# A change to a kernel

A Trainium2 kernel in raw Bass. Each change is traced through the code before it is run; then its result is given, and at the end why.

## The inputs

From the reference program:

~~~python
kernel_name = 'mk_flamingo_gated_d2_seqx_r4_0f6c3f'
~~~

The reference program's inputs, by name, type and shape:

~~~text
x: float32 [4, 1024, 256]
ctx_1024: float32 [4, 77, 256]
g_xattn: float32 [2]
g_ffn: float32 [2]
L0_xattn_wq: float32 [256, 256]
L0_xattn_bq: float32 [256]
L0_xattn_wk: float32 [256, 256]
L0_xattn_bk: float32 [256]
L0_xattn_wv: float32 [256, 256]
L0_xattn_bv: float32 [256]
L0_xattn_wo: float32 [256, 256]
L0_xattn_bo: float32 [256]
L0_ffn_w1_w: float32 [1024, 256]
L0_ffn_w1_s: float32 [1024]
L0_ffn_w2_w: float32 [1024, 256]
L0_ffn_w2_s: float32 [1024]
L0_ffn_h1_w: float32 [1024, 1024]
L0_ffn_h1_s: float32 [1024]
L0_ffn_h2_w: float32 [1024, 1024]
L0_ffn_h2_s: float32 [1024]
L0_ffn_w3_w: float32 [256, 1024]
L0_ffn_w3_s: float32 [256]
L1_xattn_ln_scale: float32 [256]
L1_xattn_ln_bias: float32 [256]
L1_xattn_Wq: float32 [256, 512]
L1_xattn_Wkv: float32 [256, 1024]
L1_xattn_Wo: float32 [512, 256]
L1_ffn_Wq: float32 [256, 512]
L1_ffn_Wkv: float32 [256, 1024]
L1_ffn_Ws: float32 [256, 8]
L1_ffn_Wo: float32 [8, 64, 256]
L1_ffn_bo: float32 [8, 256]
~~~

## The kernel

This version passes the check below. Parts that the changes do not touch are left out, as marked.

~~~python
from contextlib import ExitStack, contextmanager
import concourse.bass as bass
from concourse import mybir
F32 = mybir.dt.float32
F32R = mybir.dt.float32r
I32 = mybir.dt.int32
ALU = mybir.AluOpType
ACT = mybir.ActivationFunctionType
AX = mybir.AxisListType
P = 128
D = 256
DC = D // P
TOK = 128
PAIR = 2 * TOK
# ... lines 15 to 19 left out
    def sem(name):
        made.append(nc.alloc_semaphore(name=f"{tag}_{name}"))
        return made[-1]
# ... lines 23 to 27 left out
        self.eng, self.sem, self.n = eng, sem, 0
# ... lines 29 to 58 left out
def cross_attention(nc, ident, gate, x_src, x_dst, ctxT, wqT, wkT, wvT, woT, bias, ln2, H, tag):
    B, _, S = ctxT.shape
    HD = wqT.shape[1]
    dh = HD // H
    C = HD // P
    HC = H // C
    G = H // 4
    S2 = S + S % 2
    SCALE = float(dh) ** -0.5
# ... lines 68 to 78 left out
    with semaphores(nc, tag) as sem, ExitStack() as ctx:
        def sb(name, shape, dt=F32):
            return ctx.enter_context(nc.sbuf_tensor(f"{tag}_{name}", shape, dt))
# ... lines 82 to 103 left out
        mv = sb("mv", [P, 2, 2, 2])
        rs = sb("rs", [P, 2, 4, 2])
        xn = sb("xn", [P, 2, 2, D])
        xt = sb("xt", [P, DC, PAIR])
# ... lines 108 to 120 left out
        ps_t = ctx.enter_context(nc.psum_tensor(f"{tag}_ps_t", [P, 2, 512], F32))
        ps_o = ctx.enter_context(nc.psum_tensor(f"{tag}_ps_o", [P, C, PAIR], F32))
        ps_m = ctx.enter_context(nc.psum_tensor(f"{tag}_ps_m", [P, 512 * max(1, C // 2)], F32))
# ... lines 124 to 128 left out
        s_small = sem("small")
# ... lines 130 to 134 left out
        w_hi, w_lo, s_qb = sem("w_hi"), sem("w_lo"), sem("qb")
        stat, root_done, ln1, ln2_done = (sem(n) for n in ("stat", "root", "ln1", "ln2_done"))
# ... lines 137 to 163 left out
        def _(sp):
# ... lines 165 to 172 left out
            small = []
# ... lines 174 to 213 left out
        def _(pe):
            def k_proj(b, t):
                pe.wait_ge(s_ctx, 16 * b + 16)
                for c in range(C):
                    for k in range(DC):
                        mm = pe.matmul(ps_m[:, c * S:(c + 1) * S], wk[:, k, c * P:(c + 1) * P], cx[:, k, :],
                                       start=k == 0, stop=k == DC - 1)
                mm.then_inc(e_k, 1)
            def v_proj():
                for k in range(DC):
                    mm = pe.matmul(ps_m[0:S, 0:HD], cx[:, k, :], wv[:, k, :], start=k == 0, stop=k == DC - 1)
                mm.then_inc(e_v, 1)
            def x_transpose(n, par):
                pe.wait_ge(ln_done, n + 1)
                for c in range(DC):
                    for t in range(2):
                        at = c * PAIR + t * TOK
                        mm = pe.transpose(ps_m[:, at:at + TOK], xn[:, par, t, c * P:(c + 1) * P], ident[:, :])
                mm.then_inc(e_xt, 1)
            def q_proj(n):
                pe.wait_ge(xt_hi, n + 1)
                pe.wait_ge(xt_lo, n + 1)
                for c in range(C):
                    i = 0
                    for k in range(DC):
                        for w, a in split_passes(wq, xt_part):
                            mm = pe.matmul(ps_m[:, c * PAIR:(c + 1) * PAIR], w[:, k, c * P:(c + 1) * P],
                                           a[:, k, :], start=i == 0, stop=i == 3 * DC - 1)
                            i += 1
                mm.then_inc(e_q, 1)
            def scores(n, t, T):
                par = (t // 2) % 2
                cols = slice((t % 2) * TOK, (t % 2) * TOK + TOK)
# ... lines 247 to 278 left out
            def r_transpose(n):
                pe.wait_ge(r_wide, 2 * n + 2)
                for c in range(C):
                    for t in range(2):
                        at = c * PAIR + t * TOK
# ... lines 284 to 382 left out
        def _(act):
            own = Own(act, own_a)
            def x_parts(n):
# ... lines 386 to 388 left out
                for c in range(DC):
                    src = ps_m[:, c * PAIR:(c + 1) * PAIR]
                    if ln2:
                        ins = act.activation(xt[:, c, :], src, ACT.Identity, bias=ln_sb[:, 1, c:c + 1],
                                             scale=ln_sb[:, 0, c:c + 1])
# ... lines 394 to 400 left out
            def q_parts(n, par):
# ... lines 402 to 404 left out
                for c in range(C):
                    src = ps_m[:, c * PAIR:(c + 1) * PAIR]
# ... lines 407 to 413 left out
            def k_parts(b):
# ... lines 415 to 418 left out
                for c in range(C):
                    src = ps_m[:, c * S:(c + 1) * S]
# ... lines 421 to 505 left out
        def _(pool):
# ... lines 507 to 513 left out
            def root(n, par):
                pool.wait_ge(stat, n + 1)
                at = slice(0, 2) if ln2 else slice(par, par + 1)
                newton(own, pool, rs[:, at, 1, :], rs[:, at, 2, :], rs[:, at, 3, :])
                pool.sem_inc(root_done, 1)
# ... lines 519 to 615 left out
        def _(dve):
            own = Own(dve, own_v)
            def ln_stats(n, par, at, times, second=True):
                dve.wait_ge(x_in[at], 16 * times)
                second = second and ln2
                sources = [(x[:, at, :, :], par)]
                if second:
                    dve.wait_ge(ln1, n)
                    sources.append((xn[:, 1 - par, :, :], 1 - par))
                if not (isinstance(n, int) and n < 2):
                    dve.wait_ge(ln_done, n - 1)
                for i, (src, _) in enumerate(sources):
                    for t in range(2):
                        own.link(dve.bn_stats(stats[:, 2 * i + t, :], src[:, t, :]))
                own.wait()
                for i, (_, q) in enumerate(sources):
                    for t in range(2):
                        own.link(dve.bn_aggr(mv[:, q, t, :], stats[:, 2 * i + t, :]))
                own.wait()
                q = slice(0, 2) if second else slice(par, par + 1)
                rsqrt_guess(own, dve, mv[:, q, :, 1], rs[:, q, 0, :], rs[:, q, 1, :], rs[:, q, 2, :])
                dve.tensor_scalar(rs[:, q, 2, :].bitcast(I32), rs[:, q, 2, :].bitcast(I32), -1, RSQRT_MAGIC,
                                  ALU.mult, ALU.add).then_inc(stat, 1)
            def layer_norm(n, par, src, done):
                for t in range(2):
                    ins = dve.tensor_scalar(xn[:, par, t, :], src[:, t, :], mv[:, par, t, 0:1],
                                            rs[:, par, 2, t:t + 1], ALU.subtract, ALU.mult)
                ins.then_inc(done, 1)
# ... lines 644 to 678 left out
            def prob_lo(T, par, t, half):
                for g in range(G // 2 * half, G // 2 * (half + 1)):
                    dve.wait_ge(t_hi, G * T + g + 1)
                    cols = slice(t * TOK, (t + 1) * TOK)
# ... lines 683 to 699 left out
            def residual(n, at, times):
# ... lines 701 to 705 left out
                src = ps_m[:, 0:2 * D].rearrange("p (t d) -> p t d", t=2)
# ... lines 707 to 786 left out
class FfnWeights:
# ... lines 788 to 790 left out
        self.src = []
        self.at = {}
# ... lines 793 to 799 left out
        self.cols = col
        assert col == WCH * len(self.src)
    def chunk(self, w, name, k, a, b):
        at, width = self.at[name]
        return w[:, at + k * width + a:at + k * width + b]
def feed_forward(nc, ident, gate, x_src, x_dst, fw, w, scales, s3, exact, tag):
    BT = 4
    BLK = BT * TOK
    NB = x_src.shape[0] // BLK
    HC = fw.K["h1"]
# ... lines 810 to 814 left out
    U = 2 * HC
    with semaphores(nc, tag) as sem, ExitStack() as ctx:
        def sb(name, shape, dt=F32):
            return ctx.enter_context(nc.sbuf_tensor(f"{tag}_{name}", shape, dt))
        x = sb("x", [P, XR, BT, D])
        stats = sb("stats", [P, BT, 6])
        mv = sb("mv", [P, BT, 2])
        rs = sb("rs", [P, 4, BT])
        xn = sb("xn", [P, BT, D])
        xt = sb("xt", [P, DC, BLK]) if exact else None
# ... lines 825 to 835 left out
        stat, ln, e_xt, xt_raw, xt_hi, xt_lo = (sem(n) for n in ("stat", "ln", "pe_xt", "xt_raw", "s_xt_hi", "s_xt_lo"))
# ... lines 837 to 870 left out
        def _(pe):
            def x_transpose(b):
                pe.wait_ge(ln, b + 1)
                for c in range(DC):
                    for t in range(BT):
                        mm = pe.transpose(ps_x[:, c, t * TOK:(t + 1) * TOK], xn[:, t, c * P:(c + 1) * P], ident[:, :])
                mm.then_inc(e_xt, 1)
# ... lines 878 to 889 left out
            def body(b, u_, i_, first):
# ... lines 891 to 900 left out
                for u in range(U):
# ... lines 902 to 905 left out
                    if u < HC:
                        ready = (lambda k: ((a_hi if exact else a_raw, HC * b + k + 1), (a_lo, HC * b + k + 1)))
                        product(ps[:, u % 4, :], "h1", u, ha, ready if u == 0 else None).then_inc(e_u, 1)
                    else:
                        ready = (lambda k: ((u_hi if exact else u_raw, U * b + k + 1), (u_lo, U * b + k + 1)))
# ... lines 911 to 928 left out
        def _(act):
# ... lines 930 to 945 left out
            def body(b, u_, i_, first):
                for j in range(HC):
# ... lines 948 to 950 left out
                    act.activation(silu[:, j % 2, :], ps[:, 2 * (j % 2), :], ACT.Silu,
                                   scale=scales[:, 0, j:j + 1]).then_inc(a_silu, 1)
# ... lines 953 to 955 left out
                for u in range(U):
                    act.wait_ge(e_u, U * b + u + 1)
                    dst = (hb if u < HC else ha)[0][:, u % HC, :]
                    scale = scales[:, 2 + u // HC, u % HC:u % HC + 1]
# ... lines 960 to 972 left out
        def _(pool):
            own = Own(pool, own_p)
            def layer_norm(b, at):
                pool.wait_ge(stat, b + 1)
                if not (isinstance(b, int) and b == 0):
                    pool.wait_ge(e_xt, b)
                newton(own, pool, rs[:, 1, :], rs[:, 2, :], rs[:, 3, :])
                for t in range(BT):
                    ins = pool.tensor_scalar(xn[:, t, :], x[:, at, t, :], mv[:, t, 0:1], rs[:, 2, t:t + 1],
                                             ALU.subtract, ALU.mult)
                ins.then_inc(ln, 1)
            def x_low(b):
                if exact:
                    pool.wait_ge(xt_hi, b + 1)
                    pool.tensor_tensor(xt_part[1][:, :, :], xt[:, :, :], xt_part[0][:, :, :],
                                       ALU.subtract).then_inc(xt_lo, 1)
# ... lines 989 to 996 left out
        def _(dve):
            own = Own(dve, own_v)
            def ln_stats(b, at, times):
                dve.wait_ge(x_in[at], 16 * times)
                if not (isinstance(b, int) and b == 0):
                    dve.wait_ge(ln, b)
                for t in range(BT):
                    own.link(dve.bn_stats(stats[:, t, :], x[:, at, t, :]))
                own.wait()
                for t in range(BT):
                    own.link(dve.bn_aggr(mv[:, t, :], stats[:, t, :]))
                own.wait()
                rsqrt_guess(own, dve, mv[:, :, 1], rs[:, 0, :], rs[:, 1, :], rs[:, 2, :])
                dve.tensor_scalar(rs[:, 2, :].bitcast(I32), rs[:, 2, :].bitcast(I32), -1, RSQRT_MAGIC,
                                  ALU.mult, ALU.add).then_inc(stat, 1)
            def a_low(b, j):
                if exact:
                    dve.wait_ge(a_hi, HC * b + j + 1)
                    dve.tensor_tensor(ha[1][:, j, :], raw[:, j % 2, :], ha[0][:, j, :],
                                      ALU.subtract).then_inc(a_lo, 1)
            ln_stats(0, 0, 1)
            def body(b, u_, i, first):
                for j in range(HC):
# ... lines 1020 to 1024 left out
                    dve.scalar_tensor_tensor(out=dst, in0=ps[:, 2 * (j % 2) + 1, :], scalar=scales[:, 1, j:j + 1],
                                             in1=silu[:, j % 2, :], op0=ALU.mult, op1=ALU.mult).then_inc(a_raw, 1)
# ... lines 1027 to 1029 left out
                for u in range(U):
                    if exact:
# ... lines 1032 to 1034 left out
                        dve.tensor_tensor(dst, raw[:, u % 2, :], hi, ALU.subtract).then_inc(u_lo, 1)
                    if u == HC // 2:
                        ln_stats(b + 1, 1 - u_, i + 1 if u_ == 0 else i + 2)
                for half in range(2):
# ... lines 1039 to 1043 left out
                    dve.scalar_tensor_tensor(out=x[:, u_, t, :], in0=y[:, half, :, :], scalar=gate, in1=x[:, u_, t, :],
                                             op0=ALU.mult, op1=ALU.add).then_inc(d_y, 1)
            own.clear()
            blocks(dve, body, own)
def self_attention(nc, ident, gate, x_src, x_dst, wq_src, wk_src, wv_src, ws_src, wo_src, bo_src, B, H, topk):
    N = x_src.shape[0] // B
    NT = N // TOK
# ... lines 1051 to 1053 left out
    CP = H // 2
    PT_ = NT // 2
    SLOTS = H * NT
    UNITS = SLOTS // 2
    PS = 2 * NT
    SCALE = float(dh) ** -0.5
# ... lines 1060 to 1079 left out
    M = len(items)
    READS_ACT = ("k", "q", "v", "x", "g", "h")
    READS_DVE = ("k", "q", "v", "r", "o")
    ln_at = {1: 0, 8: 1, PS + 1: 2, PS + 8: 3}
    def count(kinds, m):
        return sum(kind in kinds for _, kind, _ in items[:m])
    ACT_M, DVE_M = count(READS_ACT, M), count(READS_DVE, M)
    R_M = 2 * CP
    with semaphores(nc, "E") as sem, ExitStack() as ctx:
        def sb(name, shape, dt=F32):
            return ctx.enter_context(nc.sbuf_tensor(f"E_{name}", shape, dt))
        xp = sb("xp", [P, 2, 2, D])
        stats = sb("stats", [P, 2, 6])
        mv = sb("mv", [P, 2, 2, 2])
        rs = sb("rs", [P, 2, 4, 2])
        xn = sb("xn", [P, 2, 2, D])
        xt = sb("xt", [P, DC, N])
# ... lines 1097 to 1103 left out
        ws = sb("ws", [P, DC, H])
        bo = sb("bo", [H, D])
        kk = sb("kk", [P, 2, 2, N], F32R)
        qq = [sb("q_hi", [P, 2, 2, N], F32R), sb("q_lo", [P, 2, 2, N], F32R)]
# ... lines 1108 to 1111 left out
        den = sb("den", [P, H, NT])
        wgt = sb("wgt", [P, 2, NT])
        wwide = sb("wwide", [P, 2, NT // 2, P])
# ... lines 1115 to 1118 left out
        o_part = [sb("o_hi", [P, CP, N], F32R), sb("o_lo", [P, CP, N], F32R)]
        logit = sb("logit", [P, NT, H])
        score = sb("score", [P, NT, H])
        before, equal = (wwide[:, :, :, :].rearrange("p n t w -> p (n t w)")[:, i * NT * H * H:(i + 1) * NT * H * H]
                         .rearrange("p (t i j) -> p t i j", i=H, j=H) for i in range(2))
        rank = sb("rank", [P, NT, H])
        one = sb("one", [P, 1])
        lower = sb("lower", [P, H, H])
        chosen = sb("chosen", [P, NT, H])
        chosenT = sb("chosenT", [H, NT, TOK])
        ps_s = ctx.enter_context(nc.psum_tensor("E_ps_s", [P, 2, N], F32))
        ps_t = ctx.enter_context(nc.psum_tensor("E_ps_t", [P, 2, 4, TOK], F32))
        ps_o = ctx.enter_context(nc.psum_tensor("E_ps_o", [P, 2, PAIR], F32))
        ps_m = ctx.enter_context(nc.psum_tensor("E_ps_m", [P, 512], F32))
        w_in, xb_in, xb_out, small = sem("w_in"), sem("xb_in"), sem("xb_out"), sem("small")
# ... lines 1134 to 1140 stand in the diff
        d_max, a_exp, t_hi, t_lo = sem("max"), sem("exp"), sem("t_hi"), sem("t_lo")
        o_other, o_sum, d_wgt, p_wide = sem("o_other"), sem("o_sum"), sem("wgt"), sem("wide")
        o_hi, o_lo = sem("s_o_hi"), sem("s_o_lo")
        a_gate, d_chosen, e_chosenT, a_chosenT, s_lower = (sem(n) for n in (
            "a_gate", "chosen_done", "pe_chosenT", "a_chosenT", "lower_made"))
        batch_done, o_read = sem("batch_done"), sem("o_read")
        pre_pe, pre_act, pre_hi, pre_dve = sem("pre_pe"), sem("pre_act"), sem("pre_hi"), sem("pre_dve")
        own_v, own_a, own_p = sem("own_v"), sem("own_a"), sem("own_p")
        def batches(eng, body, own=None, waits=True):
            if own:
                own.clear()
            with eng.Fori(0, B) as b:
                if waits:
                    eng.wait_ge(batch_done, b + 1)
                body(b)
                if own:
# ... lines 1157 to 1175 stand in the diff
            def load_w(c):
                for i, w in enumerate((wq_src, wk_src, wv_src)):
                    sp.dma_start(w_raw[:, i, :, :], w[:, c * P:(c + 1) * P].rearrange("(k p) n -> p k n", p=P)
                                 ).then_inc(w_in, 16)
            def load_xp(b, q):
                sp.dma_start(xp[:, q % 2, :, :], xp_src[b, q]).then_inc(xp_in[q % 2], 16)
            for q in range(2):
                load_xp(0, q)
            load_w(0)
            sp.dma_start(ws[:, :, :], ws_src.rearrange("(k p) n -> p k n", p=P)).then_inc(small, 16)
            sp.dma_start(bo[:, :], bo_src).then_inc(small, 16)
            for q in range(2, PT_):
                sp.wait_ge(ln, q - 1)
                load_xp(0, q)
            sp.dma_start(wo_raw, wo_src.rearrange("(c p) n -> p c n", p=P)).then_inc(wo_in, 16)
            sp.wait_ge(w_lo, 1)
            load_w(1)
# ... lines 1193 to 1205 stand in the diff
                    sp.wait_ge(m_dve, DVE_M * b + DVE_M - PT_ + q + 1)
                    sp.dma_start(xb_dst[b][:, 2 * q:2 * q + 2, :], xb[:, 2 * q:2 * q + 2, :]).then_inc(xb_out, 16)
                sp.wait_ge(xb_out, 16 * PT_ * b + 16 * PT_)
                sp.sem_inc(xb_free, 1)
            sp.sem_inc(xb_free, 1)
# ... lines 1211 to 1214 left out
        def _(pe):
            def item(m, b):
# ... lines 1217 to 1226 left out
                run(kind, arg, b).then_inc(e_m, 1)
            def run(kind, arg, b):
                if kind in "kqv":
                    c = arg[0]
                    if arg[1:] in ((0,), (0, 0)) and kind == "k":
                        pe.wait_ge(w_hi, CP * b + c + 2)
                        pe.wait_ge(w_lo, CP * b + c + 2)
                        if c == CP - 1:
                            pe.wait_ge(c_hi, PT_ * b + 2 * PT_)
                            pe.wait_ge(c_lo, PT_ * b + 2 * PT_)
# ... lines 1237 to 1239 left out
                if kind == "g":
                    return logits(arg)
                if kind == "h":
                    pe.wait_ge(d_chosen, b + 1)
                    for t in range(4):
                        mm = pe.transpose(ps_m[0:H, t * TOK:(t + 1) * TOK], chosen[:, 4 * arg + t, :], ident[:, :])
                    return mm
                if kind == "r":
                    c, n = arg
                    pe.wait_ge(p_wide, R_M * b + 2 * c + n + 1)
                    for t in range(4):
                        mm = pe.transpose(bank(kind, arg)[:, t * TOK:(t + 1) * TOK], wwide[:, n, t, :], ident[:, :])
# ... lines 1252 to 1255 left out
                for t in range(2):
                    tile = 2 * arg + t
                    cols = slice(tile * TOK, (tile + 1) * TOK)
                    out = bank(kind, arg)[:, t * D:(t + 1) * D]
                    pe.matmul(out, chosenT[:, tile, :], bo[:, :], start=True, stop=False)
                    i = 0
                    for c in range(CP):
                        for a, w in split_passes(o_part, wo):
# ... lines 1264 to 1298 stand in the diff
                j, cp, cols = head(v) % 2, (head(v) // 2) % 2, slice((v % NT) * TOK, (v % NT + 1) * TOK)
                for n in range(2):
                    for i in range(2):
                        mm = pe.matmul(ps_s[:, v % 2, n * 512:(n + 1) * 512], qq[i][:, cp, j, cols],
                                       kk[:, cp, j, n * 512:(n + 1) * 512], start=i == 0, stop=i == 1)
                mm.then_inc(e_s, 1)
            def p_transpose(v, b):
                for g in range(2):
                    if v:
                        pe.wait_ge(t_lo, 2 * SLOTS * b + 2 * (v - 1) + g + 1)
                    for i in range(4):
                        at = (4 * g + i) * P
                        mm = pe.transpose(ps_t[:, g, i, :], prob[:, v % 2, at:at + P], ident[:, :])
                    mm.then_inc(e_t, 1)
            def pv(u, half, b):
                h = u // PT_
# ... lines 1315 to 1317 left out
                for i in range(KC // 2 * half, KC // 2 * (half + 1)):
                    for n, a in enumerate(pt):
                        mm = pe.matmul(ps_o[:, u % 2, :], vv[:, (h // 2) % 2, i, h % 2, :], a[:, u % 2, i, :],
                                       start=i == 0 and n == 0, stop=i == KC - 1 and n == 1)
# ... lines 1322 to 1343 stand in the diff
                    pe.wait_ge(m_dve, DVE_M * b + count(READS_DVE, m))
            def body(b):
                for v in range(SLOTS):
                    pe.wait_ge(a_exp, SLOTS * b + v + 1)
                    if v + 2 < SLOTS:
                        ready(v + 2, b)
# ... lines 1350 to 1353 left out
                    if v >= 2:
                        u = v // 2 - 1
                        if u % (2 * PT_) == 0 and u and v % 2 == 0:
# ... lines 1357 to 1365 left out
                scores(0)
                scores(1)
                for m in range(AT[SLOTS] + 2, M):
                    item(m, b)
# ... lines 1370 to 1415 stand in the diff
        def _(act):
            own = Own(act, own_a)
            def split_weights(n):
                act.wait_ge(w_in, 48 * n)
                for k in range(DC):
                    act.activation(wq[0][:, k, :, :].rearrange("p j (r w) -> p j r w", r=2),
                                   spread(w_raw[:, 0, k, :].rearrange("p (j w) -> p j w", j=2).unsqueeze(2), 2, 2),
                                   ACT.Copy)
                act.activation(wk[0][:, :, :], w_raw[:, 1, :, :], ACT.Copy)
                act.activation(wv[0][:, :, :], w_raw[:, 2, :, :], ACT.Copy).then_inc(w_hi, 1)
            def convert(q):
                cols = slice(q * PAIR, (q + 1) * PAIR)
                act.activation(xt_part[0][:, :, cols], xt[:, :, cols], ACT.Copy).then_inc(c_hi, 1)
            def exp(v, b):
# ... lines 1430 to 1432 left out
                act.activation(prob[:, v % 2, :], ps_s[:, v % 2, :], ACT.Exp, bias=negmax[:, v % 4:v % 4 + 1],
                               scale=1.0, accum_out=den[:, head(v), v % NT:v % NT + 1]).then_inc(a_exp, 1)
            def prob_hi(v, b):
# ... lines 1436 to 1438 left out
                for g in range(2):
                    act.wait_ge(e_t, 2 * SLOTS * b + 2 * v + g + 1)
                    act.activation(pt[0][:, u % 2, 4 * g:4 * g + 4, (v % 2) * TOK:(v % 2 + 1) * TOK],
                                   ps_t[:, g, :, :], ACT.Copy).then_inc(t_hi, 1)
            def other_half(u, b):
# ... lines 1444 to 1446 left out
                if (u // PT_) % 2 == 0:
                    ins = act.activation(ot_other[0:64, :], ps_o[64:P, u % 2, :], ACT.Copy)
                else:
                    ins = act.activation(ot_other[64:P, :], ps_o[0:64, u % 2, :], ACT.Copy)
                ins.then_inc(o_other, 1)
            def out_hi(c, n, b):
                act.wait_ge(m_dve, DVE_M * b + count(READS_DVE, r_item(c, n) + 1))
                act.activation(o_part[0][:, c, n * 512:(n + 1) * 512], ot[:, n, :], ACT.Copy).then_inc(o_hi, 1)
            def item(m, b):
                slot, kind, arg = items[m]
                if kind in READS_ACT:
                    c = arg[0] if kind in "kqv" else 0
                    if kind == "x" and arg == 0:
                        act.wait_ge(xb_free, b + 1)
                    act_item(act, kind, arg, lambda: act.wait_ge(e_m, M * b + m + 1), m_act, (c + 1) % 2)
                elif kind == "r":
# ... lines 1463 to 1474 stand in the diff
                act.activation(score[:, :, :], logit[:, :, :], ACT.Exp, scale=-1.0).then_inc(a_gate, 1)
                for v in range(SLOTS):
                    if v - 1 in AT:
                        item(AT[v - 1], b)
                    if v % PS == 1:
                        split_weights(CP * b + v // PS + 2)
                    if v == (CP - 1) * PS:
                        act.wait_ge(m_act, ACT_M * b + count(READS_ACT, AT[PS + 15] + 1))
                        for q in range(PT_):
# ... lines 1484 to 1490 left out
                for m in range(AT[SLOTS], M):
                    item(m, b)
                exp(0, b + 1)
                exp(1, b + 1)
            exp(0, 0)
            exp(1, 0)
            batches(act, body, own)
        @block.gpsimd
        def _(pool):
            own = Own(pool, own_p)
            def split_weights(n):
                pool.wait_ge(w_hi, n)
                for k in range(DC):
                    pool.tensor_tensor(wq[1][:, k, :, :].rearrange("p j (r w) -> p j r w", r=2),
                                       spread(w_raw[:, 0, k, :].rearrange("p (j w) -> p j w", j=2).unsqueeze(2), 2, 2),
# ... lines 1506 to 1519 stand in the diff
                pool.tensor_tensor(xt_part[1][:, :, cols], xt[:, :, cols], xt_part[0][:, :, cols],
                                   ALU.subtract).then_inc(c_lo, 1)
            def widen(c, n, b):
                pool.wait_ge(d_wgt, CP * b + c + 1)
                if c:
                    pool.wait_ge(e_m, M * b + r_item(c - 1, n) + 1)
                pool.tensor_tensor(wwide[:, n, :, :].rearrange("p t (j w) -> p t j w", j=2),
                                   spread(wgt[:, :, 4 * n:4 * n + 4].rearrange("p j t -> p t j").unsqueeze(3), 3, dh),
                                   one[:, :].unsqueeze(2).unsqueeze(3).broadcast_to([P, 4, 2, dh]),
                                   ALU.mult).then_inc(p_wide, 1)
            def out_lo(c, n, b):
                pool.wait_ge(o_hi, R_M * b + 2 * c + n + 1)
                cols = slice(n * 512, (n + 1) * 512)
                pool.tensor_tensor(o_part[1][:, c, cols], ot[:, n, :], o_part[0][:, c, cols],
                                   ALU.subtract).then_inc(o_lo, 1)
            own.link(pool.memset(one[:, :], 1.0))
# ... lines 1536 to 1548 stand in the diff
                for v in range(SLOTS):
                    c, s = v // PS, v % PS
                    if s == 1:
# ... lines 1552 to 1559 stand in the diff
                        for q in range(PT_):
                            convert(q, PT_ * b + PT_ + q)
                    if s == PS - 1:
                        widen(c, 0, b)
# ... lines 1564 to 1566 left out
        def _(dve):
            own = Own(dve, own_v)
            def ln_stats(q, n, times):
                dve.wait_ge(xp_in[q % 2], 16 * times)
                if not (isinstance(n, int) and n < 2):
                    dve.wait_ge(ln, n - 1)
                for t in range(2):
                    own.link(dve.bn_stats(stats[:, t, :], xp[:, q % 2, t, :]))
                own.wait()
                for t in range(2):
                    own.link(dve.bn_aggr(mv[:, q % 2, t, :], stats[:, t, :]))
                own.wait()
# ... lines 1579 to 1584 stand in the diff
                                  negate=True).then_inc(d_max, 1)
            CHOOSE_STEPS = 8
            def choose(step, b):
                other = spread(score[:, :, :].unsqueeze(2), 2, H)
                mine = spread(score[:, :, :].unsqueeze(3), 3, H)
# ... lines 1590 to 1601 left out
                elif step == 4:
                    ins = dve.tensor_tensor(equal, equal, spread(lower[:, :, :].unsqueeze(1), 1, NT), ALU.mult)
# ... lines 1604 to 1614 left out
            def prob_lo(v, b):
                u = v // 2
                for g in range(2):
                    dve.wait_ge(t_hi, 2 * SLOTS * b + 2 * v + g + 1)
                    at = (slice(None), u % 2, slice(4 * g, 4 * g + 4), slice((v % 2) * TOK, (v % 2 + 1) * TOK))
                    dve.tensor_tensor(pt[1][at], ps_t[:, g, :, :], pt[0][at], ALU.subtract).then_inc(t_lo, 1)
            def out_sum(u, b):
                dve.wait_ge(o_other, UNITS * b + u + 1)
                rows = slice(0, 64) if (u // PT_) % 2 == 0 else slice(64, P)
                cols = slice((u % PT_) * PAIR, (u % PT_ + 1) * PAIR)
                dve.tensor_tensor(ot_raw[rows, cols], ps_o[rows, u % 2, :], ot_other[rows, :],
                                  ALU.add).then_inc(o_sum, 1)
            def weights_of(c, b):
# ... lines 1628 to 1633 left out
                dve.tensor_tensor(wgt[:, :, :], wgt[:, :, :], chosen[:, :, 2 * c:2 * c + 2].rearrange("p t j -> p j t"),
                                  ALU.mult).then_inc(d_wgt, 1)
            def item(m, b):
                slot, kind, arg = items[m]
                if kind in "kqv":
                    dve.wait_ge(m_act, ACT_M * b + count(READS_ACT, m + 1))
                    dve_item(dve, kind, arg, m_dve, (arg[0] + 1) % 2)
                elif kind == "r":
                    c, n = arg
                    dve.wait_ge(e_m, M * b + m + 1)
                    dve.wait_ge(o_sum, UNITS * b + 2 * PT_ * (c + 1))
                    if c:
                        dve.wait_ge(o_lo, R_M * b + 2 * (c - 1) + n + 1)
                    dve.tensor_tensor(ot[:, n, :], ot_raw[:, n * 512:(n + 1) * 512], bank(kind, arg),
                                      ALU.mult).then_inc(m_dve, 1)
                elif kind == "o":
                    dve.wait_ge(e_m, M * b + m + 1)
                    if arg == 0:
                        dve.wait_ge(xb_in, 16 * b + 16)
# ... lines 1653 to 1663 stand in the diff
            dve.sem_inc(batch_done, 1)
            dve.sem_inc(o_read, 1)
            def body(b):
                for v in range(SLOTS):
# ... lines 1668 to 1670 left out
                        row_max(v + 2, b)
                    prob_lo(v, b)
                    if v < CHOOSE_STEPS:
                        choose(v, b)
# ... lines 1675 to 1680 stand in the diff
                        out_sum((v - 3) // 2, b)
                out_sum(UNITS - 1, b)
                for n in range(2):
                    item(AT[SLOTS] + n, b)
                for n in range(2):
                    cols = slice(n * 512, (n + 1) * 512)
                    dve.wait_ge(o_hi, R_M * b + 2 * CP - 1 + n)
                    dve.tensor_tensor(o_part[1][:, CP - 1, cols], ot[:, n, :], o_part[0][:, CP - 1, cols],
                                      ALU.subtract).then_inc(o_lo, 1)
# ... lines 1690 to 1692 left out
                dve.sem_inc(batch_done, 1)
                for m in range(AT[SLOTS] + 2, M):
                    item(m, b)
                dve.wait_ge(m_dve, DVE_M * b + DVE_M)
                dve.sem_inc(o_read, 1)
            batches(dve, body, own)
def ffn_weights(nc, fw, w, scales, s3, scale_src, s3_src, inexact, ident, tag):
    N = len(fw.src)
    RING = 4
    with semaphores(nc, tag) as sem, ExitStack() as ctx:
# ... lines 1703 to 1707 left out
        small, rounded, diffed, worst_of, transposed = (sem(n) for n in (
# ... lines 1709 to 1711 left out
        def _(sp):
            for i, src in enumerate(fw.src):
                if i >= RING:
                    sp.wait_ge(diffed, i - RING + 1)
                sp.dma_start(stage[:, i % RING, :].rearrange("p (k n) -> p k n", n=src.shape[2]),
                             src).then_inc(loaded[i % RING], 16)
            for i, v in enumerate(scale_src):
                sp.dma_start(scales[:, i, :], v).then_inc(small, 16)
            sp.dma_start(s3[:, :], spread(s3_src.rearrange("(a n) -> a n", a=1), 0, P)).then_inc(small, 16)
            sp.wait_ge(small, 16 * (len(scale_src) + 1))
        @block.scalar
        def _(act):
            for i in range(N):
                act.wait_ge(loaded[i % RING], 16 * (i // RING + 1))
                act.activation(w[:, i * WCH:(i + 1) * WCH], stage[:, i % RING, :], ACT.Copy).then_inc(rounded, 1)
        @block.gpsimd
        def _(pool):
            for i in range(N):
# ... lines 1730 to 1732 left out
                pool.tensor_tensor(rest[:, i % 2, :], stage[:, i % RING, :], w[:, i * WCH:(i + 1) * WCH],
                                   ALU.subtract).then_inc(diffed, 1)
# ... lines 1735 to 1746 left out
        def _(pe):
            pe.wait_ge(worst_of, N + 1)
            pe.transpose(ps[0:1, 0:P], worst[:, N:N + 1], ident[:, :]).then_inc(transposed, 1)
def load_full(nc, fw, w):
    with semaphores(nc, "G") as sem, nc.Block() as block:
        loaded = sem("full_loaded")
        @block.sync
        def _(sp):
            for i, src in enumerate(fw.src):
                sp.dma_start(w[:, i * WCH:(i + 1) * WCH].rearrange("p (k n) -> p k n", n=src.shape[2]),
                             src).then_inc(loaded, 16)
            sp.wait_ge(loaded, 16 * len(fw.src))
def ffn_either_way(nc, ident, gate, x_src, x_dst, t):
    fw = FfnWeights(*(t[f"L0_ffn_{n}T"] for n in ("w1_w", "w2_w", "h1_w", "h2_w", "w3_w")))
    scale_src = [t[f"L0_ffn_{n}_s"] for n in ("w1", "w2", "h1", "h2")]
    with ExitStack() as ctx:
        scales = ctx.enter_context(nc.sbuf_tensor("ffn_scales", [P, 4, fw.K["h1"]], F32))
        s3 = ctx.enter_context(nc.sbuf_tensor("ffn_s3", [P, D], F32))
        inexact = ctx.enter_context(nc.sbuf_tensor("ffn_inexact", [1, 1], F32))
        with nc.sbuf_tensor("ffn_w_rounded", [P, fw.cols], F32R) as w:
# ... lines 1767 to 1770 left out
        with nc.Else():
            with nc.sbuf_tensor("ffn_w_full", [P, fw.cols], F32) as w:
                load_full(nc, fw, w)
                feed_forward(nc, ident, gate, x_src, x_dst, fw, w, scales, s3, False, "G")
def constants(nc, ident, gates, g_xattn, g_ffn):
    with semaphores(nc, "S") as sem, nc.Block() as block:
# ... lines 1777 to 1788 left out
        def _(pool):
            pool.memset(ident[:, :], 0.0).then_inc(ident_zero, 1)
# ... lines 1791 to 1794 left out
def gated_layers(nc, t, only=None):
    T = t["x"].shape[0]
    x1, x2, x3 = (nc.dram_tensor(f"x{i}", [T, D], F32, kind="Internal").ap() for i in range(1, 4))
    with ExitStack() as ctx:
        ident = ctx.enter_context(nc.sbuf_tensor("ident", [P, P], F32))
# ... lines 1800 to 1819 left out
        for layer, src, dst in zip(layers, (t["x"], x1, x2, x3), (x1, x2, x3, t["out"])):
            layer(src, dst)
def laid_out(inputs):
    import numpy as np
    def cols(v):
# ... lines 1825 to 1854 left out
~~~

## The check

Each version is built for the chip and then run in the instruction-level simulator with its race detector on. The run must end, and the outputs must be finite and agree with the reference within bounds. A version can fail by a data race, a semaphore race, a deadlock, NaN or inf, wrong values, a read of memory that it has not written, or a refusal by the build. The simulator fills memory that was never written with NaN and refuses most reads of bytes that still belong to an earlier tile. The race detector takes semaphore waits and drains, with what follows from them, as order. Queue order serves between TensorE's matmuls and transposes, except in the row-tile case below; on another engine it does not order a compute instruction's write after an earlier compute instruction's read, whatever the distance. It also counts as data races, when nothing orders them, two engines on one PSUM bank and 32-partition quadrant, reads included; two matmuls from different row tiles of one tiling mode into one bank and quadrant; and two Pool instructions in which different Q7 cores both read or both write the same 16 partitions, the cores being counted from each operand's start partition. A wait on an engine's compute instruction covers its earlier compute instructions. Most reads of SBUF or PSUM bytes last written under another tensor's name are refused, padding included.

## Change 1, to the kernel above

~~~diff
--- before.py
+++ after.py
@@ -1134,7 +1134,7 @@
         wo_in, xb_free = sem("wo_in"), sem("xb_free")
         xp_in = [sem("xp_in0"), sem("xp_in1")]
         w_hi, w_lo, wo_hi, wo_lo = sem("s_w_hi"), sem("s_w_lo"), sem("s_wo_hi"), sem("s_wo_lo")
-        stat, ln = sem("stat"), sem("ln")
+        stat, rooted, ln = sem("stat"), sem("root"), sem("ln")
         c_hi, c_lo = sem("convert_hi"), sem("convert_lo")
         e_s, e_t, e_pv, e_m = sem("pe_s"), sem("pe_t"), sem("pe_pv"), sem("pe_item")
         m_act, m_dve = sem("item_act"), sem("item_dve")
@@ -1157,19 +1157,17 @@
                     own.clear()
         def head(v):
             return v // NT
-        def bank(kind, n):
+        banks = (ps_m[:, :], ps_t[:, 0, :, :].rearrange("p t q -> p (t q)"),
+                 ps_t[:, 1, :, :].rearrange("p t q -> p (t q)"), ps_o[:, :, :].rearrange("p t q -> p (t q)"))
+        def bank(kind, arg):
             if kind == "o":
-                return (ps_m[:, :], ps_t[:, 0, :, :].rearrange("p t q -> p (t q)"),
-                        ps_t[:, 1, :, :].rearrange("p t q -> p (t q)"), ps_o[:, :, :].rearrange("p t q -> p (t q)"))[n]
-            if kind == "r" and n == (CP - 1, 1):
-                return ps_t[:, 0, :, :].rearrange("p t q -> p (t q)")
-            return ps_m[:, :]
+                return banks[arg]
+            return banks[1] if (kind, arg) == ("r", (CP - 1, 1)) else banks[0]
         def r_item(c, n):
             return AT[(PS * (c + 1) + 2 if c < CP - 1 else SLOTS) + n]
         def at_x(q):
             return [m for m, (_, kind, arg) in enumerate(items) if kind == "x" and arg == q][0]
-        first_items = ([("k", (n,)) for n in range(2)] + [("q", (j, n)) for j in range(2) for n in range(2)]
-                       + [("v", (n,)) for n in range(2)])
+        first_items = [i for n in range(2) for i in (("k", (n,)), ("q", (0, n)), ("q", (1, n)), ("v", (n,)))]
         block = ctx.enter_context(nc.Block())
         @block.sync
         def _(sp):
@@ -1193,13 +1191,13 @@
             def body(b, ahead):
                 sp.wait_ge(batch_done, b + 1)
                 for c in range(CP):
-                    sp.wait_ge(w_lo, CP * b + c + 2)
-                    if not (isinstance(b, int) and c == CP - 1):
-                        load_w((c + 2) % CP)
                     if c < 2:
                         for q in (2 * c, 2 * c + 1):
                             sp.wait_ge(ln, PT_ * b + PT_ + q - 1)
                             load_xp(ahead, q)
+                    sp.wait_ge(w_lo, CP * b + c + 2)
+                    if not (isinstance(b, int) and c == CP - 1):
+                        load_w((c + 2) % CP)
                 sp.wait_ge(c_lo, PT_ * b + 2 * PT_)
                 sp.dma_start(xb, xb_src[b]).then_inc(xb_in, 16)
                 for q in range(PT_):
@@ -1264,35 +1262,35 @@
                             i += 1
                             mm = pe.matmul(out, a[:, c, cols], w[:, c, :], start=False, stop=i == 3 * CP)
                 return mm
-            def x_transpose(q, done):
+            def x_transpose(q, done, out=ps_m):
                 pe.wait_ge(ln, done)
                 for k in range(DC):
                     for t in range(2):
                         at = k * PAIR + t * TOK
-                        mm = pe.transpose(ps_m[:, at:at + TOK], xn[:, q % 2, t, k * P:(k + 1) * P], ident[:, :])
+                        mm = pe.transpose(out[:, at:at + TOK], xn[:, q % 2, t, k * P:(k + 1) * P], ident[:, :])
                 return mm
-            def logits(q):
+            def logits(q, at=0):
                 for t in range(2):
                     for k in range(DC):
                         cols = slice((2 * q + t) * TOK, (2 * q + t + 1) * TOK)
-                        mm = pe.matmul(ps_m[:, t * H:(t + 1) * H], xt[:, k, cols], ws[:, k, :],
+                        mm = pe.matmul(ps_m[:, (at + t) * H:(at + t + 1) * H], xt[:, k, cols], ws[:, k, :],
                                        start=k == 0, stop=k == DC - 1)
                 return mm
-            def k_proj(n):
+            def k_proj(n, out=ps_m):
                 for i, (k, (w, a)) in enumerate((k, x) for k in range(DC) for x in split_passes(wk, xt_part)):
-                    mm = pe.matmul(ps_m[:, :], w[:, k, :], a[:, k, n * 512:(n + 1) * 512], start=i == 0,
+                    mm = pe.matmul(out[:, :], w[:, k, :], a[:, k, n * 512:(n + 1) * 512], start=i == 0,
                                    stop=i == 3 * DC - 1)
                 return mm
-            def q_proj(j, n):
+            def q_proj(j, n, out=ps_m):
                 for i, (k, (w, a)) in enumerate((k, x) for k in range(DC) for x in split_passes(wq, xt_part)):
-                    mm = pe.matmul(ps_m[:, :], w[:, k, j, :], a[:, k, n * 512:(n + 1) * 512], start=i == 0,
+                    mm = pe.matmul(out[:, :], w[:, k, j, :], a[:, k, n * 512:(n + 1) * 512], start=i == 0,
                                    stop=i == 3 * DC - 1)
                 return mm
-            def v_proj(n):
+            def v_proj(n, out=ps_m):
                 for t in range(4):
                     cols = slice((4 * n + t) * TOK, (4 * n + t + 1) * TOK)
                     for i, (k, (a, w)) in enumerate((k, x) for k in range(DC) for x in split_passes(xt_part, wv)):
-                        mm = pe.matmul(ps_m[:, t * P:(t + 1) * P], a[:, k, cols], w[:, k, :], start=i == 0,
+                        mm = pe.matmul(out[:, t * P:(t + 1) * P], a[:, k, cols], w[:, k, :], start=i == 0,
                                        stop=i == 3 * DC - 1)
                 return mm
             def scores(v):
@@ -1322,22 +1320,23 @@
                 if half:
                     mm.then_inc(e_pv, 1)
             for q in range(PT_):
-                if q:
-                    pe.wait_ge(pre_act, 2 * q)
-                x_transpose(q, q + 1).then_inc(pre_pe, 1)
-                pe.wait_ge(pre_act, 2 * q + 1)
-                if q == 0:
-                    pe.wait_ge(small, 32)
-                logits(q).then_inc(pre_pe, 1)
-            pe.wait_ge(pre_act, 2 * PT_)
+                x_transpose(q, q + 1, banks[q]).then_inc(pre_pe, 1)
             pe.wait_ge(w_hi, 1)
             pe.wait_ge(w_lo, 1)
-            pe.wait_ge(c_hi, PT_)
-            pe.wait_ge(c_lo, PT_)
             for i, (f, arg) in enumerate(first_items):
-                if i:
-                    pe.wait_ge(pre_dve, i)
-                {"k": k_proj, "q": q_proj, "v": v_proj}[f](*arg).then_inc(pre_pe, 1)
+                if i % 4 == 0:
+                    pe.wait_ge(c_hi, PT_ // 2 * (i // 4 + 1))
+                    pe.wait_ge(c_lo, PT_ // 2 * (i // 4 + 1))
+                if i < 4:
+                    pe.wait_ge(pre_act, i + 1)
+                else:
+                    pe.wait_ge(pre_dve, i - 3)
+                {"k": k_proj, "q": q_proj, "v": v_proj}[f](*arg, out=banks[i % 4]).then_inc(pre_pe, 1)
+            pe.wait_ge(small, 32)
+            pe.wait_ge(pre_dve, len(first_items) - 3)
+            for q in range(PT_):
+                mm = logits(q, 2 * q)
+            mm.then_inc(pre_pe, 1)
             def ready(v, b):
                 if v % PS == 0 and v:
                     m = AT[v - PS + 10] + 1
@@ -1370,46 +1369,47 @@
             pe.wait_ge(pre_dve, len(first_items))
             scores(0)
             scores(1)
+            pe.wait_ge(pre_act, PT_ + 1)
             pe.wait_ge(wo_hi, 1)
             pe.wait_ge(wo_lo, 1)
             batches(pe, body)
-        def act_item(act, kind, arg, ready, done, par):
+        def act_item(act, kind, arg, ready, done, par, src=ps_m):
             ready()
             if kind == "k":
                 cols = slice(arg[-1] * 512, arg[-1] * 512 + 512)
-                act.activation(kk[0:64, par, 0, cols], ps_m[0:64, :], ACT.Copy)
-                ins = act.activation(kk[64:P, par, 1, cols], ps_m[64:P, :], ACT.Copy)
+                act.activation(kk[0:64, par, 0, cols], src[0:64, :], ACT.Copy)
+                ins = act.activation(kk[64:P, par, 1, cols], src[64:P, :], ACT.Copy)
             elif kind == "q":
                 j, n = arg[-2:]
-                ins = act.activation(qq[0][:, par, j, n * 512:(n + 1) * 512], ps_m[:, :], ACT.Copy, scale=SCALE)
+                ins = act.activation(qq[0][:, par, j, n * 512:(n + 1) * 512], src[:, :], ACT.Copy, scale=SCALE)
             elif kind == "v":
                 n = arg[-1]
                 ins = act.activation(vv[:, par, 4 * n:4 * n + 4, :, 0:dh],
-                                     ps_m[:, :].rearrange("p (t j w) -> p t j w", t=4, j=2), ACT.Copy)
+                                     src[:, :].rearrange("p (t j w) -> p t j w", t=4, j=2), ACT.Copy)
             elif kind == "x":
                 ins = act.activation(xt[:, :, arg * PAIR:(arg + 1) * PAIR],
-                                     ps_m[:, :].rearrange("p (k q) -> p k q", k=DC), ACT.Copy)
+                                     src[:, :].rearrange("p (k q) -> p k q", k=DC), ACT.Copy)
             elif kind == "h":
                 ins = act.activation(chosenT[:, 4 * arg:4 * arg + 4, :],
-                                     ps_m[0:H, :].rearrange("h (t q) -> h t q", t=4), ACT.Copy)
+                                     src[0:H, :].rearrange("h (t q) -> h t q", t=4), ACT.Copy)
             else:
                 ins = act.activation(logit[:, 2 * arg:2 * arg + 2, :],
-                                     ps_m[:, 0:2 * H].rearrange("p (t h) -> p t h", t=2), ACT.Copy)
+                                     src[:, 0:2 * H].rearrange("p (t h) -> p t h", t=2), ACT.Copy)
             ins.then_inc(done, 1)
-        def dve_item(dve, kind, arg, done, par):
+        def dve_item(dve, kind, arg, done, par, src=ps_m):
             if kind == "k":
                 cols = slice(arg[-1] * 512, arg[-1] * 512 + 512)
-                dve.tensor_tensor(kk[64:P, par, 0, cols], ps_m[0:64, :], kk[0:64, par, 0, cols], ALU.subtract)
-                ins = dve.tensor_tensor(kk[0:64, par, 1, cols], ps_m[64:P, :], kk[64:P, par, 1, cols], ALU.subtract)
+                dve.tensor_tensor(kk[64:P, par, 0, cols], src[0:64, :], kk[0:64, par, 0, cols], ALU.subtract)
+                ins = dve.tensor_tensor(kk[0:64, par, 1, cols], src[64:P, :], kk[64:P, par, 1, cols], ALU.subtract)
             elif kind == "q":
                 j, n = arg[-2:]
                 cols = slice(n * 512, (n + 1) * 512)
-                ins = dve.scalar_tensor_tensor(out=qq[1][:, par, j, cols], in0=ps_m[:, :], scalar=SCALE,
+                ins = dve.scalar_tensor_tensor(out=qq[1][:, par, j, cols], in0=src[:, :], scalar=SCALE,
                                                in1=qq[0][:, par, j, cols], op0=ALU.mult, op1=ALU.subtract)
             else:
                 n = arg[-1]
                 ins = dve.tensor_tensor(vv[:, par, 4 * n:4 * n + 4, :, dh:P],
-                                        ps_m[:, :].rearrange("p (t j w) -> p t j w", t=4, j=2),
+                                        src[:, :].rearrange("p (t j w) -> p t j w", t=4, j=2),
                                         vv[:, par, 4 * n:4 * n + 4, :, 0:dh], ALU.subtract)
             ins.then_inc(done, 1)
         @block.scalar
@@ -1463,12 +1463,14 @@
                     out_hi(*arg, b)
             split_weights(1)
             for q in range(PT_):
-                act_item(act, "x", q, lambda: act.wait_ge(pre_pe, 2 * q + 1), pre_act, 0)
-                act.wait_ge(pre_act, 2 * q + 1)
+                act_item(act, "x", q, lambda: act.wait_ge(pre_pe, q + 1), pre_act, 0, banks[q])
+                act.wait_ge(pre_act, q + 1)
                 convert(q)
-                act_item(act, "g", q, lambda: act.wait_ge(pre_pe, 2 * q + 2), pre_act, 0)
             for i, (kind, arg) in enumerate(first_items):
-                act_item(act, kind, arg, lambda: act.wait_ge(pre_pe, 2 * PT_ + i + 1), pre_hi, 0)
+                act_item(act, kind, arg, lambda: act.wait_ge(pre_pe, PT_ + i + 1), pre_hi, 0, banks[i % 4])
+            act.wait_ge(pre_pe, PT_ + len(first_items) + 1)
+            act.activation(logit[:, :, :], ps_m[:, 0:NT * H].rearrange("p (t h) -> p t h", h=H),
+                           ACT.Copy).then_inc(pre_act, 1)
             act.wait_ge(wo_in, 16)
             act.activation(wo[0][:, :, :], wo_raw, ACT.Copy).then_inc(wo_hi, 1)
             def body(b):
@@ -1506,14 +1508,10 @@
                                        wq[0][:, k, :, :].rearrange("p j (r w) -> p j r w", r=2), ALU.subtract)
                 pool.tensor_tensor(wk[1][:, :, :], w_raw[:, 1, :, :], wk[0][:, :, :], ALU.subtract)
                 pool.tensor_tensor(wv[1][:, :, :], w_raw[:, 2, :, :], wv[0][:, :, :], ALU.subtract).then_inc(w_lo, 1)
-            def layer_norm(q, n, wait_xn):
+            def root(q, n):
                 pool.wait_ge(stat, n + 1)
-                wait_xn()
                 newton(own, pool, rs[:, q % 2, 1, :], rs[:, q % 2, 2, :], rs[:, q % 2, 3, :])
-                for t in range(2):
-                    ins = pool.tensor_scalar(xn[:, q % 2, t, :], xp[:, q % 2, t, :], mv[:, q % 2, t, 0:1],
-                                             rs[:, q % 2, 2, t:t + 1], ALU.subtract, ALU.mult)
-                ins.then_inc(ln, 1)
+                pool.sem_inc(rooted, 1)
             def convert(q, n):
                 pool.wait_ge(c_hi, n + 1)
                 cols = slice(q * PAIR, (q + 1) * PAIR)
@@ -1536,13 +1534,13 @@
             own.step(pool.memset(lower[:, :, :], 1.0))
             pool.affine_select(out=lower[:, :, :], in_=lower[:, :, :], compare_op=ALU.is_gt, fill=0.0,
                                base=0, pattern=[[1, H], [-1, H]], channel_multiplier=0).then_inc(s_lower, 1)
-            layer_norm(0, 0, lambda: None)
-            layer_norm(1, 1, lambda: None)
+            root(0, 0)
+            root(1, 1)
             split_weights(1)
             for q in range(PT_):
                 convert(q, q)
                 if q + 2 < PT_:
-                    layer_norm(q + 2, q + 2, lambda: pool.wait_ge(pre_pe, 2 * q + 1))
+                    root(q + 2, q + 2)
             pool.wait_ge(wo_hi, 1)
             pool.tensor_tensor(wo[1][:, :, :], wo_raw, wo[0][:, :, :], ALU.subtract).then_inc(wo_lo, 1)
             def body(b):
@@ -1552,8 +1550,7 @@
                         split_weights(CP * b + c + 2)
                     if v in ln_at:
                         q = ln_at[v]
-                        layer_norm(q, PT_ * b + PT_ + q,
-                                   lambda: pool.wait_ge(e_m, M * b + at_x(q - 2) + 1) if q >= 2 else None)
+                        root(q, PT_ * b + PT_ + q)
                     if c and s in (4, 5):
                         out_lo(c - 1, s - 4, b)
                     if v == (CP - 1) * PS + 4:
@@ -1579,6 +1576,13 @@
                 rsqrt_guess(own, dve, mv[:, q % 2, :, 1], rs[:, q % 2, 0, :], rs[:, q % 2, 1, :], rs[:, q % 2, 2, :])
                 dve.tensor_scalar(rs[:, q % 2, 2, :].bitcast(I32), rs[:, q % 2, 2, :].bitcast(I32), -1, RSQRT_MAGIC,
                                   ALU.mult, ALU.add).then_inc(stat, 1)
+            def layer_norm(q, n, wait_xn):
+                dve.wait_ge(rooted, n + 1)
+                wait_xn()
+                for t in range(2):
+                    ins = dve.tensor_scalar(xn[:, q % 2, t, :], xp[:, q % 2, t, :], mv[:, q % 2, t, 0:1],
+                                            rs[:, q % 2, 2, t:t + 1], ALU.subtract, ALU.mult)
+                ins.then_inc(ln, 1)
             def row_max(v, b):
                 dve.wait_ge(e_s, SLOTS * b + v + 1)
                 dve.tensor_reduce(negmax[:, v % 4:v % 4 + 1], ps_s[:, v % 2, :], AX.X, ALU.max,
@@ -1653,11 +1657,15 @@
                     rows = xb[:, 2 * arg:2 * arg + 2, :]
                     dve.scalar_tensor_tensor(out=rows, in0=bank(kind, arg).rearrange("p (t d) -> p t d", t=2),
                                              scalar=gate, in1=rows, op0=ALU.mult, op1=ALU.add).then_inc(m_dve, 1)
+            for q in range(2):
+                ln_stats(q, q, 1)
             for q in range(PT_):
-                ln_stats(q, q, q // 2 + 1)
+                layer_norm(q, q, lambda: dve.wait_ge(pre_pe, q - 1) if q >= 2 else None)
+                if q + 2 < PT_:
+                    ln_stats(q + 2, q + 2, 2)
             for i, (kind, arg) in enumerate(first_items):
                 dve.wait_ge(pre_hi, i + 1)
-                dve_item(dve, kind, arg, pre_dve, 0)
+                dve_item(dve, kind, arg, pre_dve, 0, banks[i % 4])
             row_max(0, 0)
             row_max(1, 0)
             dve.wait_ge(s_lower, 1)
@@ -1675,6 +1683,10 @@
                     if v in ln_at:
                         q = ln_at[v]
                         ln_stats(q, PT_ * b + PT_ + q, (b + 1) * (PT_ // 2) + q // 2 + 1)
+                    if v - 3 in ln_at:
+                        q = ln_at[v - 3]
+                        layer_norm(q, PT_ * b + PT_ + q,
+                                   lambda: dve.wait_ge(e_m, M * b + at_x(q - 2) + 1) if q >= 2 else None)
                     if v % PS == PS - 1:
                         weights_of(v // PS, b)
                     if v % 2 and v >= 3:
~~~

### Trace

**Step 1, the hunks.**
- Semaphore `rooted` is added.
- The tuple inside `bank` becomes `banks` (ps_m, ps_t 0, ps_t 1, ps_o). `first_items` becomes k, q0, q1, v for n=0, then for n=1.
- SP body: the `load_xp` calls move before the `w_lo` wait.
- PE helpers gain `out`, and `logits` gains `at`.
- PE prologue: four transposes go into four banks, then eight items over `banks[i % 4]`, then one logits group in ps_m. A `pre_act` wait for PT_+1 follows `scores(1)`.
- `act_item` and `dve_item` gain `src`.
- ACT prologue: the x items, then the first items, then one whole `logit` copy.
- Pool `layer_norm` becomes `root`. The normalize step moves to DVE, at `v - 3 in ln_at` in the loop.
- DVE prologue interleaves `ln_stats` and `layer_norm`.

**Step 2, sizes.** The code has `PT_ = NT // 2` and `banks[q]` for q < PT_. The two 512-column halves of N give N=1024, NT=8, PT_=4. PSUM is ps_s 4 banks, ps_t 2, ps_o 1, ps_m 1, which is 8. Each entry of `banks` is 512 fp32, one whole bank. The logits group needs NT*H = 8H columns of ps_m, far below 512 for a small H.

**Step 3, DVE and Pool prologue.** `ln_stats(0)` and `ln_stats(1)` raise `stat` to 2, and Pool's roots raise `rooted` to 2. `layer_norm(0)` waits rooted 1 and ends with ln 1. `ln_stats(2)` waits ln 1 and xp_in[0] at 32, and SP issues that load after `wait_ge(ln, 1)`. `layer_norm(2)` waits rooted 3 and pre_pe 1.
Is there a cycle? Pool reaches `root(2,2)` after `convert(0)`, which needs c_hi 1, from pre_act 1, from pre_pe 1, from ln 1. All of these precede `layer_norm(2)`, so the chain is open. Last trip: `layer_norm(3)` waits rooted 4 and pre_pe 2. Its xn[1] was read by transpose 1, whose increment is pre_pe 2.

**Step 4, is the `rooted` increment early?** `pool.sem_inc` is a separate instruction after `newton`. FFN's Pool `layer_norm` reads `rs[:, 2, :]` straight after `newton`, and `root` in `cross_attention` has the same shape as the new one. That usage indicates that `newton` waits for its last write; its body is left out. DVE's rewrite of rs for q+2 follows its wait on ln q+1, which covers its own read, and rooted q+1, which covers Pool's.

**Step 5, PE items.** i=0: c_hi and c_lo 2 cover tokens 0–511, and pre_act 1 frees bank 0. i=3: pre_act 4 frees ps_o. i=4: pre_dve 1 means DVE read item 0, and DVE itself waited pre_hi 1, so both readers are done. i=7: pre_dve 4. Logits: pre_dve 5 means item 4, the last user of ps_m, is done; small 32 covers ws, and pre_act 4 covers xt. While PE writes ps_m, the DVE items 5–7 use banks 1–3. ACT waits pre_pe 4+8+1=13, exactly the total of increments. `scores` and later `p_transpose` follow pre_dve 8, so ps_t and ps_o are free. The first loop item into ps_m follows pre_act 5. The PSUM accesses are ordered.

**Step 6, the SP move.** In c=0 the loads wait ln 4b+3 and 4b+4, already reached before the batch. In c=1 they wait 4b+5 and 4b+6, produced by DVE at v=4 and v=11. `load_w(3)` is then issued after w_lo 4b+3, raised by Pool at v=17. `load_w(2)` precedes it, and the split at v=17 needs only that load. No cycle appears.

**Step 7, loop normalize.** The calls fall at v=4, 11, 20, 27. `ln_stats` for q=2 at v=17 needs ln 4b+5, given at v=4; q=3 at v=24 needs v=11. Pool roots at 1, 8, 17, 24 need `stat` from the same DVE slots. Could PE reach an x item before DVE can normalize? The item table is left out, so this is not claimed. The order `AT[PS + 15]` for the last of them fits slots near 28–31, after 27.

**Step 8, operands.** DVE `tensor_scalar` takes two [P,1] fp32 scalars in SBUF, which share a dtype. This is legal.

**Step 9, what went with the removed ACT logit items?** Before, the last `logit` write incremented pre_act to 8, PE did `pe.wait_ge(pre_act, 2 * PT_)` before the first item, and ACT then waited pre_pe 9. So ACT's own later instructions were ordered after that write.
Now ACT runs `act.activation(logit[:, :, :], ...).then_inc(pre_act, 1)`, the wo copy, `exp(0, 0)`, `exp(1, 0)`, and then `act.activation(score[:, :, :], logit[:, :, :], ACT.Exp, scale=-1.0)` as the first body line. Which wait orders that read after the write?
- `act.wait_ge(wo_in, 16)` comes from SP and says nothing of ACT.
- The exps depend on the scores, and PE issues `scores(0)` and `scores(1)` before `pe.wait_ge(pre_act, PT_ + 1)`. Row maxima follow the scores only.
- `batch_done` 1 comes from DVE after `row_max(1, 0)` and s_lower 1, with no path from pre_act 5.
- The wait on pre_act 5 exists only on PE, and no PE increment after it is awaited by ACT before the score line.

The Trainium skill's VectorE page reports a ScalarE statistic read stale by the next op with no semaphore, so queue order is no completion order. Three ACT instructions lie between here, so the bytes may well be right on silicon; a detector that takes waits and drains as order still sees an unordered read after write. `own.clear()` runs before `Fori`. Its body is left out; if it only settles own_a, it does not help, since the logit copy is not linked. A drain inside it would close this.

**Step 10, weighing.** Banks, counts and the moved normalize step close on printed lines. The remaining open place is certain on every schedule unless `own.clear()` drains: ACT's whole-`logit` copy against the first batch's `score` read. The forecast is a data race on `logit` in SBUF, with the hidden `clear` as the main route to a pass.

Verdict before the run: it fails with a data race (chance of passing: 42 in 100).

### Result

The version failed with a data race.

~~~text
RaceCondition: Single-core race (core 0)
READ(E_logit) without proper synchronization with prior op WRITE(E_logit) which is Activation instruction #1075, but this READ is only synchronized with Activation instructions through #1074.
Prior Instruction I-15842 : ACT Activation wait:S[E_pre_pe]>=13 out=[dt.float32@E_logit_set:[[64, 128], [1, 64]]] in=[dt.float32@E_ps_m_set:[[512, 128], [1, 64]], 0, 1, 0] func=ActivationFunctionType.Copy  update:S[E_pre_act]++1
Current Instruction I-15857 : ACT Activation wait:S[E_batch_done]>=R[Activation_tmp_15854] out=[dt.float32@E_score_set:[[64, 128], [1, 64]]] in=[dt.float32@E_logit_set:[[64, 128], [1, 64]], 0, -1, 0] func=ActivationFunctionType.Exp  update:S[E_a_gate]++1
~~~

## Trying a fix

Step 9 found it. Activation #1075 is the `logit` copy: it waits for `pre_pe` 13 and raises `pre_act` to 5, PT_ + 1, which ACT never awaits. The `score` line is covered only through #1074. ACT has to wait for that count before `batches`; after `exp(1, 0)` is late enough.

~~~diff
--- before.py
+++ after.py
@@ -1497,4 +1497,5 @@
             exp(0, 0)
             exp(1, 0)
+            act.wait_ge(pre_act, PT_ + 1)
             batches(act, body, own)
         @block.gpsimd
~~~

The four x items and the `logit` copy make exactly five increments of `pre_act`, all ahead of the new wait, so it completes and orders the first read of `logit`. The copy needs only PE work issued before `scores(0)`, so no cycle arises. The remaining risk is in the batch loop, which the first fault may have hidden: the slots of the x items are left out, and the normalize step moved to DVE could meet a deadlock or another race there. Chance of passing: 85 in 100.

The patched version passed the check.

The pass confirms that a wait on the write's own count was all the check still missed; the patched version was not run on a chip. The patch cures the fault. It adds one ACT wait per run of the block and gives up no part of the change. The wait need not stand before `batches`: one in the body ahead of the `score` line would give the same order. No other printed place needs mending. The deadlock or race in the batch loop that the forecast feared did not show.

## Why change 1 failed

The deciding rule is the check's: waits and drains order a read after a write on the same engine, and ACT's own queue does not. Before the change PE awaited all eight counts of `pre_act`, by `pe.wait_ge(pre_act, 2 * PT_)`, ahead of the first items, and ACT then awaited `pre_pe` 9, which passed that order back to ACT.

For the chip it is unclear. The Trainium skill's VectorE page reports stale same-engine reads between adjacent instructions, and one intervening DVE op removed them. Three ACT instructions stand between here, and no chip run is shown.

The trace in hindsight. The forecast was right, by the real cause. Step 9 decided it and holds: it named the copy, the `score` read, and PE's wait for `pre_act` 5 coming too late to help ACT. Step 5's count of 13 for `pre_pe` matches the message, and the 8H columns of step 2 fit the printed width of 64.

The failing run settles the one doubt that held up the chance of a pass: the left-out `own.clear()` gives no order for this write. Step 4 rested on the unprinted body of `newton`, and step 7 guessed at the item table. The failing run does not settle the item table; the pass of the patched version shows that the check found no fault there.

To carry over. When prologue work is moved behind the waits that used to follow it, look for each later same-engine reader of its output and find what orders it: a drain, or a wait on that engine for the write's increment or for that of a later compute instruction of the writing engine. A wait for it on another engine helps only if a later increment from there is awaited before the read.
